# First LayerNorm of the next batch: the normalising step moves from the Vector engine to GpSimd

A Trainium2 kernel in raw Bass, reviewed for correctness before it was run.

## The reference

~~~python
import numpy as np
import jax
import jax.numpy as jnp
def _softmax(x, axis=-1):
    return jax.nn.softmax(x, axis=axis)
def _gelu(x):
    return jax.nn.gelu(x, approximate=True)
def _silu(x):
    return jax.nn.silu(x)
def _sigmoid(x):
    return jax.nn.sigmoid(x)
def _layernorm(x, axis=-1, eps=1e-05):
    m = jnp.mean(x, axis=axis, keepdims=True)
    v = jnp.var(x, axis=axis, keepdims=True)
    return (x - m) / jnp.sqrt(v + eps)
def _scatter_add(tgt, idx, src, axis=0):
    return tgt.at[idx].add(src)
def _segment_sum(src, seg, n):
    return jax.ops.segment_sum(src, seg, n)
kernel_name = 'mk_flamingo_gated_d1_seqx_r2_4d1db9'
def setup_inputs(seed: int=0):
    np.random.seed(seed)
    _w = jnp.asarray
    def _rec_inputs():
        import jax
        import jax.numpy as jnp
        _rk = jax.random.key(seed)
        x = -0.0002928 + 1 * jax.random.normal(jax.random.fold_in(_rk, 1), (8, 512, 512), jnp.float32)
        _lenS = 512 - jax.random.randint(jax.random.fold_in(_rk, 7), (8,), 0, max(1, 512 // 4) + 1, jnp.int32)
        _lenS2 = 512 - jax.random.randint(jax.random.fold_in(_rk, 8), (8,), 0, max(1, 512 // 4) + 1, jnp.int32)
        _ctx_1024P = jax.random.normal(jax.random.fold_in(_rk, 11), (8, 16, 512), jnp.float32)
        _ctx_1024c = jax.random.dirichlet(jax.random.fold_in(_rk, 511), 0.3 * jnp.ones((16,), jnp.float32), (8, 512))
        _ctx_1024t = jnp.einsum('bsk,bkd->bsd', _ctx_1024c, _ctx_1024P)
        _ctx_1024t = _ctx_1024t * jax.lax.rsqrt(jnp.mean(jnp.square(_ctx_1024t)) + 1e-12) * 0.953939
        ctx_1024 = -1.39393e-06 + 0.999914 * (_ctx_1024t + 0.3 * jax.random.normal(jax.random.fold_in(_rk, 611), (8, 512, 512), jnp.float32))
        _g = jax.random.normal(jax.random.fold_in(_rk, 9001), (2, 1), jnp.float32)
        _g = jnp.sign(_g) * jnp.maximum(jnp.abs(_g), 1.0) + (_g == 0) * 1.0
        g_xattn = _g[0]
        g_ffn = _g[1]
        return (x, ctx_1024, g_xattn, g_ffn)
    x, ctx_1024, g_xattn, g_ffn = _rec_inputs()
    def _L0_xattn_setup():
        import jax, jax.numpy as jnp
        import numpy as np
        import math
        EMBED_DIM = 512
        NUM_HEADS = 16
        HEAD_DIM = EMBED_DIM // NUM_HEADS
        SCALE = math.sqrt(HEAD_DIM)
        key = jax.random.key(seed)
        ks = jax.random.split(key, 12)
        B, S, D = (2, 1024, EMBED_DIM)
        s = 1.0 / math.sqrt(D)
        return {'query': jax.random.normal(ks[0], (B, S, D), jnp.float32), 'key': jax.random.normal(ks[1], (B, S, D), jnp.float32), 'value': jax.random.normal(ks[2], (B, S, D), jnp.float32), 'Wq': jax.random.normal(ks[3], (D, D), jnp.float32) * s, 'bq': jax.random.normal(ks[4], (D,), jnp.float32) * 0.01, 'Wk': jax.random.normal(ks[5], (D, D), jnp.float32) * s, 'bk': jax.random.normal(ks[6], (D,), jnp.float32) * 0.01, 'Wv': jax.random.normal(ks[7], (D, D), jnp.float32) * s, 'bv': jax.random.normal(ks[8], (D,), jnp.float32) * 0.01, 'Wo': jax.random.normal(ks[9], (D, D), jnp.float32) * s, 'bo': jax.random.normal(ks[10], (D,), jnp.float32) * 0.01}
    _L0_xattn_all = _L0_xattn_setup()
    _L0_xattn_in = {k: v for k, v in _L0_xattn_all.items() if k in ('Wq', 'bq', 'Wk', 'bk', 'Wv', 'bv', 'Wo', 'bo')}
    del _L0_xattn_all
    def _L0_ffn_setup():
        import jax, jax.numpy as jnp
        import numpy as np
        import math
        E = 8
        K = 2
        CF = 1.2
        D = 512
        H = 2048
        key = jax.random.key(seed)
        k0, k1, k2, k3 = jax.random.split(key, 4)
        B, T = (8, 1024)
        x_btd = jax.random.normal(k0, (B, T, D), jnp.float32)
        Wr = jax.random.normal(k1, (D, E), jnp.float32) / np.sqrt(D)
        br = jnp.zeros((E,), jnp.float32)
        W1 = jax.random.normal(k2, (E, D, H), jnp.float32) / np.sqrt(D)
        b1 = jnp.zeros((E, H), jnp.float32)
        W2 = jax.random.normal(k3, (E, H, D), jnp.float32) / np.sqrt(H)
        b2 = jnp.zeros((E, D), jnp.float32)
        return dict(x_btd=x_btd, Wr=Wr, br=br, W1=W1, b1=b1, W2=W2, b2=b2)
    _L0_ffn_all = _L0_ffn_setup()
    _L0_ffn_in = {k: v for k, v in _L0_ffn_all.items() if k in ('Wr', 'br', 'W1', 'b1', 'W2', 'b2')}
    del _L0_ffn_all
    return {'x': x, 'ctx_1024': ctx_1024, 'g_xattn': g_xattn, 'g_ffn': g_ffn, 'L0_xattn_Wq': _L0_xattn_in['Wq'], 'L0_xattn_bq': _L0_xattn_in['bq'], 'L0_xattn_Wk': _L0_xattn_in['Wk'], 'L0_xattn_bk': _L0_xattn_in['bk'], 'L0_xattn_Wv': _L0_xattn_in['Wv'], 'L0_xattn_bv': _L0_xattn_in['bv'], 'L0_xattn_Wo': _L0_xattn_in['Wo'], 'L0_xattn_bo': _L0_xattn_in['bo'], 'L0_ffn_Wr': _L0_ffn_in['Wr'], 'L0_ffn_br': _L0_ffn_in['br'], 'L0_ffn_W1': _L0_ffn_in['W1'], 'L0_ffn_b1': _L0_ffn_in['b1'], 'L0_ffn_W2': _L0_ffn_in['W2'], 'L0_ffn_b2': _L0_ffn_in['b2']}
def reference(x, ctx_1024, g_xattn, g_ffn, L0_xattn_Wq, L0_xattn_bq, L0_xattn_Wk, L0_xattn_bk, L0_xattn_Wv, L0_xattn_bv, L0_xattn_Wo, L0_xattn_bo, L0_ffn_Wr, L0_ffn_br, L0_ffn_W1, L0_ffn_b1, L0_ffn_W2, L0_ffn_b2):
    import jax
    import jax.numpy as jnp
    def _L0_xattn_ref(query, key, value, Wq, bq, Wk, bk, Wv, bv, Wo, bo):
        import jax, jax.numpy as jnp
        import numpy as np
        import math
        EMBED_DIM = 512
        NUM_HEADS = 16
        HEAD_DIM = EMBED_DIM // NUM_HEADS
        SCALE = math.sqrt(HEAD_DIM)
        B, S, D = query.shape
        H, Hd = (NUM_HEADS, HEAD_DIM)
        def proj(x, W, b):
            return (x @ W.T + b).reshape(B, S, H, Hd).transpose(0, 2, 1, 3)
        Q = proj(query, Wq, bq)
        K = proj(key, Wk, bk)
        V = proj(value, Wv, bv)
        scores = jnp.einsum('bhqd,bhkd->bhqk', Q, K) / SCALE
        attn = jax.nn.softmax(scores, axis=-1)
        out = jnp.einsum('bhqk,bhkd->bhqd', attn, V)
        out = out.transpose(0, 2, 1, 3).reshape(B, S, D)
        return out @ Wo.T + bo
    def _L0_ffn_ref(x_btd, Wr, br, W1, b1, W2, b2):
        import jax, jax.numpy as jnp
        import numpy as np
        import math
        E = 8
        K = 2
        CF = 1.2
        D = 512
        H = 2048
        B, T, Dm = x_btd.shape
        N = B * T
        x = x_btd.reshape(N, Dm)
        cap = int(math.ceil(CF * N / E))
        probs = jax.nn.softmax(x @ Wr + br, axis=-1)
        gates, ids = jax.lax.top_k(probs, K)
        flat_ids = ids.reshape(-1)
        flat_g = gates.reshape(-1)
        M = N * K
        order = jnp.lexsort((-flat_g, flat_ids))
        s_ids = flat_ids[order]
        s_tok = (order // K).astype(jnp.int32)
        s_g = flat_g[order]
        counts = jnp.bincount(flat_ids, length=E)
        starts = jnp.concatenate([jnp.zeros((1,), counts.dtype), jnp.cumsum(counts)[:-1]])
        rank = jnp.arange(M) - starts[s_ids]
        valid = rank < cap
        pos = jnp.where(valid, s_ids * cap + rank, E * cap)
        disp_tok = jnp.zeros((E * cap + 1,), jnp.int32).at[pos].set(s_tok)[:E * cap]
        disp_g = jnp.zeros((E * cap + 1,), x.dtype).at[pos].set(s_g)[:E * cap]
        xg = x[disp_tok].reshape(E, cap, Dm)
        h = jax.nn.silu(jnp.einsum('ecd,edh->ech', xg, W1) + b1[:, None, :])
        out = jnp.einsum('ech,ehd->ecd', h, W2) + b2[:, None, :]
        gated = out * disp_g.reshape(E, cap, 1)
        y = jnp.zeros((N, Dm), x.dtype).at[disp_tok].add(gated.reshape(E * cap, Dm))
        return y.reshape(B, T, Dm)
    x = x + jnp.tanh(g_xattn[0]) * _L0_xattn_ref(_layernorm(x, axis=-1), ctx_1024, ctx_1024, L0_xattn_Wq, L0_xattn_bq, L0_xattn_Wk, L0_xattn_bk, L0_xattn_Wv, L0_xattn_bv, L0_xattn_Wo, L0_xattn_bo)
    x = x + jnp.tanh(g_ffn[0]) * _L0_ffn_ref(_layernorm(x, axis=-1), L0_ffn_Wr, L0_ffn_br, L0_ffn_W1, L0_ffn_b1, L0_ffn_W2, L0_ffn_b2)
    return x
_drawn_inputs = setup_inputs
def setup_inputs(seed=0):
    import zlib
    import numpy as np
    out = dict(_drawn_inputs(seed))
    spreads = {'L0_ffn_br': (0.0, 0.1), 'L0_ffn_b1': (0.0, 0.376), 'L0_ffn_b2': (0.0, 0.1)}
    factors = {'L0_xattn_bq': 22.62, 'L0_xattn_bk': 64.0, 'L0_xattn_bv': 5.125, 'L0_xattn_bo': 5.907}
    for name, (base, spread) in spreads.items():
        noise = np.random.default_rng([zlib.crc32(name.encode()), seed]).standard_normal(out[name].shape)
        drawn = base * np.exp(spread * noise) if base else spread * noise
        out[name] = jnp.asarray(drawn.astype(out[name].dtype))
    for name, factor in factors.items():
        out[name] = (out[name] * factor).astype(out[name].dtype)
    return out
~~~

## The kernel before

This version passed the check below.

Parts that the change does not touch are left out, as marked.

~~~python
import math
from contextlib import ExitStack
import concourse.bass as bass
from concourse import mybir
B, S, D = 8, 512, 512
H, HD = 16, 32
E, F = 8, 2048
N = B * S
CAP = math.ceil(1.2 * N / E)
P = 128
KT = D // P
NT = N // P
NG = H // 4
MT = F // P
C = 5
CP = CAP // C
assert C * CP == CAP and CP <= P
EPS = 1e-5
SX = 16.0
SW = 256.0
SQ = 16.0
SA = 64.0
f32, f16, bf16, i32 = mybir.dt.float32, mybir.dt.float16, mybir.dt.bfloat16, mybir.dt.int32
ALU = mybir.AluOpType
ACT = mybir.ActivationFunctionType
AX = mybir.AxisListType
SP_HEADS, POOL_HEADS = (0, 1), (2, 3)
HOT = 8
VP = 5
Y_BANK = (4, 5, 4, 5, 4)
NQ = 8
QK_ORDER = [("q", 0), ("k", 0), ("q", 1), ("q", 2), ("q", 3), ("k", 1), ("k", 2), ("k", 3)]
UNITS = 4 * NG
LAG_B, LAG_C = 6, 7
SLOTS = UNITS + LAG_C
LN_SLOT = LAG_B
V_HALF = ((0, 0), (1, 1), (3, 3), (4, 5))
V_SLOT = [last for _, last in V_HALF]
X2T_SLOT, LG_SLOT = 2, 4
GROUP_END = [LAG_C + 4 * g + 3 for g in range(NG)]
GROUP_NORM = [t + 3 if t < UNITS else min(t + 2, SLOTS) for t in GROUP_END]
# ... lines 42 to 57 left out
def layer_kernel(nc, x, ctx_in, g_x, g_f, Wq, bq, Wk, bk, Wv, bv, Wo, bo, Wr, br, W1, b1, W2, b2, out):
    x2_split = nc.dram_tensor("x2_split", (N, 2 * D), f16, kind="Internal").ap()
# ... lines 60 to 65 left out
    with stack:
        def sem(name):
            return stack.enter_context(nc.semaphore(name))
        def holder(es):
            return lambda name, shape, dt: es.enter_context(nc.sbuf_tensor(name, shape, dt))
# ... lines 71 to 76 left out
        psum = stack.enter_context(nc.psum_tensor("psum", [P, 8, 512], f32))
# ... lines 78 to 87 left out
        minus_half = sb("minus_half", [P, 1], f32)
        xin = sb("xin", [P, KT, D], f32)
        cin = sb("cin", [P, KT, D], f32)
        xn = sb("xn", [P, KT, D], f32)
        xres = sb("xres", [P, KT, D], f32)
        x2n = sb("x2n", [P, KT, D], f32)
# ... lines 94 to 108 left out
        stats = sb("stats", [P, 2, KT, 6], f32)
        mv = sb("mv", [P, 2, KT, 2], f32)
        var_eps = sb("var_eps", [P, 2, KT], f32)
        rstd = sb("rstd", [P, 2, KT], f32)
        att.close()
        ffn = ExitStack()
# ... lines 115 to 167 left out
        RING = (0, 1, 2, 4)
# ... lines 169 to 249 left out
        ln_var = [sem("ln1_var"), sem("ln2_var")]
        ln_rstd = [sem("ln1_rstd"), sem("ln2_rstd")]
        xn_ready, x2n_ready = sem("xn_ready"), sem("x2n_ready")
        act_hi = sem("act_hi")
        qk32_ready, qk_split = sem("qk32_ready"), sem("qk_split")
# ... lines 255 to 277 left out
        PARTS = ((0, 0), (0, 1), (1, 0))
        ROWS = (("hi", "lo", "hi"), ("hi", "hi", "lo"))
        CHUNKS = ((0, 308), (308, CAP))
        def settle(eng):
            eng.sem_inc(settled, 1)
        def stack_heads(eng, n, m0, m1, signal, heads=range(4)):
# ... lines 284 to 302 left out
        def _(sp):
            sp.dma_start(xin[:, :, :], x_b[0]).then_inc(x_in, 16)
            raw = [pt[:, 0:2].rearrange("p a b s -> p (a b) s"), pt[:, 2:4].rearrange("p a b s -> p (a b) s"),
                   v32[:, :, :], xres[:, :, :]]
# ... lines 307 to 323 left out
            def store_rows(b):
                for tt in range(KT):
                    copied(sp, use_before, ("o", tt), b)
                    settle(sp)
                    sp.dma_start(out_b[b - 1, tt], xres[:, tt, :]).then_inc(x1_stored, 16)
                for tt in range(KT):
                    sp.wait_ge(x2hl_ready, KT * b + (tt + 1 - KT))
                    settle(sp)
                    sp.dma_start(x2_b[b - 1, tt], x2hl[:, tt, :]).then_inc(x2_stored, 16)
            def batch(b, first, last):
                if not last:
                    sp.wait_ge(xn_ready, KT * b + KT)
                    settle(sp)
                    sp.dma_start(xin[:, :, :], x_b[b + 1]).then_inc(x_in, 16)
                    sp.wait_ge(act_hi, 2 * KT * b + 2 * KT)
                    settle(sp)
                    sp.dma_start(cin[:, :, :], c_b[b + 1]).then_inc(c_in, 16)
                sp.wait_ge(norm_done, NG * b)
                settle(sp)
                sp.wait_ge(qk_split, NQ * b + 1)
                stack_heads(sp, 0, 0, 1, [stk_q0] * 4)
                sp.wait_ge(qk_split, NQ * b + 2)
                stack_heads(sp, 1, 0, 1, stk_k0)
                sp.wait_ge(qk_split, NQ * b + 5)
                stack_heads(sp, 0, 1, KT, [stk_rest] * 4)
                sp.wait_ge(qk_split, NQ * b + 8)
                stack_heads(sp, 1, 1, KT, [stk_rest] * 4, SP_HEADS)
                for g in range(NG):
                    copied(sp, use, ("mT", g), b)
                    for part in range(2):
                        dst = stk[96 + part:97 + part, 0, 4 * g:4 * g + 4, :].rearrange("o h (t q) -> o (h t) q", q=P)
                        sp.dma_start(dst, mrow[:, g, part, :]).then_inc(mrow_in[g], 16)
                    if g == 0:
                        if not first:
                            store_rows(b)
                            sp.wait_ge(x1_stored, 16 * KT * b)
                            sp.wait_ge(x2n_ready, KT * b)
                        settle(sp)
                        sp.dma_start(xres[:, :, :], x_b[b]).then_inc(xres_in, 16)
            batch(0, True, False)
            with sp.Fori(1, B - 1) as b:
                batch(b, False, False)
            batch(B - 1, False, True)
            store_rows(B)
            attention_over(sp)
            sp.dma_start(b1_rows[:, :], b1.rearrange("e (m p) -> (e m) p", p=P)).then_inc(b1_in, 16)
            def chunk(n, i, src, parts):
                if not (isinstance(n, int) and n < 2):
                    sp.wait_ge(chunk_split, 4 * n - 4)
                dst = stage[:, i % 2, :].rearrange("p (k d) -> p k d", k=parts)
                sp.dma_start(dst, src.rearrange("(k p) d -> p k d", p=P)).then_inc(chunk_in[i % 2], 16)
            def w1_chunks(e):
                for i in range(4):
                    chunk(8 * e + i, i, W1[e, i * P:(i + 1) * P, :], 1)
            w1_chunks(0)
            def expert(e, last):
                sp.wait_ge(y_biased, C * e)
                sp.dma_start(b2b[:, :], b2[bass.ds(e, 1), :].to_broadcast((CP, D))).then_inc(b2_in, 16)
                for i in range(4):
                    chunk(8 * e + 4 + i, i, W2[e, i * 4 * P:(i + 1) * 4 * P, :], 4)
                if not last:
                    w1_chunks(e + 1)
            expert(0, False)
            with sp.Fori(1, E - 1) as e:
                expert(e, False)
            expert(E - 1, True)
        @block.gpsimd
        def _(pool):
            g = nc.gpsimd
            g.memset(ident[:, :], 0.0).then_inc(ident_zero, 1)
            g.memset(ones32[:, :], 1.0).then_inc(consts_ready, 1)
            g.memset(minus_half[:, :], -0.5).then_inc(consts_ready, 1)
            g.memset(x2n[:, :, :], 0.0).then_inc(consts_ready, 1)
            pool.wait_ge(ident_zero, 1)
            g.affine_select(out=ident[:, :], in_=ident[:, :], compare_op=ALU.not_equal, fill=1.0, base=0,
                            pattern=[[-1, P]], channel_multiplier=1).then_inc(consts_ready, 1)
            g.iota(first8[:, :], pattern=[[-1, E]], channel_multiplier=0, base=E,
                   allow_small_or_imprecise_dtypes=True).then_inc(consts_ready, 1)
            pool.wait_ge(consts_ready, 5)
            def inverse_deviation(which, tt, n):
                pool.wait_ge(ln_mv[which], n + 1)
                settle(pool)
                g.tensor_scalar(var_eps[:, which, tt:tt + 1], mv[:, which, tt, 1:2], EPS, 1.0 / SX ** 2,
                                ALU.add, ALU.mult).then_inc(ln_var[which], 1)
                pool.wait_ge(ln_var[which], n + 1)
                g.tensor_tensor(rstd[:, which, tt:tt + 1], var_eps[:, which, tt:tt + 1], minus_half[:, :],
                                ALU.pow).then_inc(ln_rstd[which], 1)
            for tt in range(KT):
                inverse_deviation(0, tt, tt)
            def batch(b, last):
                heads_stacked(pool, b)
                for i, (which, m) in enumerate(QK_ORDER):
                    n = "qk".index(which)
                    pool.wait_ge(qk32_ready, NQ * b + i + 1)
                    copied(pool, use, ("qk", i), b)
                    g.tensor_tensor(qks[:, n, 1, m, :], qk32[:, i % 4, :], qks[:, n, 0, m, :],
                                    ALU.subtract).then_inc(qk_split, 1)
                pool.wait_ge(qk_split, NQ * b + NQ)
                settle(pool)
                stack_heads(g, 1, 1, KT, [stk_rest_pool] * 4, POOL_HEADS)
                if not last:
                    for tt in range(KT):
                        inverse_deviation(0, tt, KT * b + (KT + tt))
                pool.wait_ge(xres_in, 16 * b + 16)
                pool.wait_ge(tgbo_ready, 1)
                for tt in range(KT):
                    g.tensor_tensor(xres[:, tt, :], xres[:, tt, :], tgbo[:, :], ALU.add).then_inc(xres_biased, 1)
                for gr in range(NG):
                    pool.wait_ge(norm_done, NG * b + gr + 1)
                    pool.wait_ge(a_ready, NG * b + gr)
                    settle(pool)
                    g.tensor_scalar(a32[:, :], t32[:, :], SA, bias[:, 8 + gr:9 + gr], ALU.mult, ALU.add).then_inc(a32_ready, 1)
                    pool.wait_ge(a32_ready, NG * b + gr + 1)
                    pool.wait_ge(a_hi, NG * b + gr + 1)
                    g.tensor_tensor(aT[:, 1, gr, :], a32[:, :], aT[:, 0, gr, :], ALU.subtract).then_inc(a_ready, 1)
                for tt in range(KT):
                    inverse_deviation(1, tt, KT * b + tt)
            batch(0, False)
            with pool.Fori(1, B - 1) as b:
                batch(b, False)
            batch(B - 1, True)
            attention_over(pool)
            iota = dict(base=0, allow_small_or_imprecise_dtypes=True)
            g.memset(tri[:, :], 1.0).then_inc(r_consts, 1)
            g.memset(reset[:, :], 1.0).then_inc(r_consts, 1)
            g.iota(tok[:, :], pattern=[[P, NT]], channel_multiplier=1, **iota).then_inc(r_consts, 1)
            g.iota(c_row[:, :], pattern=[[1, C]], channel_multiplier=0, **iota).then_inc(r_consts, 1)
            g.iota(iota_p[:, :], pattern=[[1, CP]], channel_multiplier=0, **iota).then_inc(r_consts, 1)
            g.memset(ones[:, :], 1.0).then_inc(r_consts, 1)
            g.iota(tile_no[:, :], pattern=[[1, NT]], channel_multiplier=0, **iota).then_inc(r_consts, 1)
            g.iota(row_no[:, :], pattern=[[0, NT]], channel_multiplier=1, **iota).then_inc(r_consts, 1)
            g.memset(bit_f[:, :, :], float(1 << BITS - 2)).then_inc(r_consts, 1)
            for k in range(3):
                g.memset(bits_i[:, k, :], (k + 1) << BITS - 2).then_inc(r_consts, 1)
                g.memset(cand[:, k, :], (k + 1) << BITS - 2).then_inc(r_consts, 1)
            g.memset(tau[:, :], 0).then_inc(r_consts, 1)
            g.tensor_copy(ident16[:, :], ident[:, :]).then_inc(r_consts, 1)
            pool.wait_ge(r_consts, 17)
            for k, numbers in enumerate((tile_no, row_no)):
                g.tensor_copy(parts[:, :, :, k], numbers[:, :].rearrange("p (o t) -> p o t", o=1).to_broadcast(
                    (P, E, NT))).then_inc(r_consts, 1)
            g.affine_select(out=tri[:, :], in_=tri[:, :], compare_op=ALU.is_gt, fill=0.0, base=0,
                            pattern=[[1, P]], channel_multiplier=-1).then_inc(r_consts, 1)
            g.memset(reset[:, :].rearrange("p (e t) -> p e t", e=E)[:, :, 0:1], 0.0).then_inc(r_consts, 1)
            def gather(n):
                pool.wait_ge(tab_read, 3 * n + 3)
                pool.wait_ge(xgT_full, 8 * n)
                settle(pool)
                for c in range(C):
                    g.indirect_dma_start(
                        out=xg[:, c, :], out_offset=None, in_=x2_split[:, :],
                        in_offset=bass.IndirectOffsetOnAxis(ap=idx_new[:, c:c + 1], axis=0)).then_inc(xg_in, 16)
            for i in range(4):
                pool.wait_ge(chunk_hi, i + 1)
                pool.wait_ge(stage_scaled, i + 1)
                for q in range(4):
                    cols = slice(q * F // 4, (q + 1) * F // 4)
                    g.tensor_tensor(w1[:, 1, i, cols], stage[:, i % 2, cols], w1[:, 0, i, cols],
                                    ALU.subtract).then_inc(chunk_split, 1)
            pool.wait_ge(r_step, R_KEEP)
            pool.wait_ge(r_tanh, 1)
            gate = r["g"][:, :].rearrange("p (e t) -> p e t", e=E)
            gate_steps = [0]
            def step(instruction):
                instruction.then_inc(gate_step, 1)
                gate_steps[0] += 1
                pool.wait_ge(gate_step, gate_steps[0])
            step(g.tensor_tensor(r["g"][:, :], r["g"][:, :], r["keep"][:, :], ALU.mult))
            step(g.tensor_scalar(r["g"][:, :], r["g"][:, :], tgf[:, 1:2], None, ALU.mult))
            for k in range(2, VP):
                step(g.tensor_copy(parts[:, :, :, k], gate))
                if k < VP - 1:
                    step(g.tensor_tensor(gate, gate, parts[:, :, :, k], ALU.subtract))
            assert gate_steps[0] == GATE_STEPS
            gather(0)
            def expert(e, last):
                for m in range(MT):
                    pool.wait_ge(h_hi, MT * e + m + 1)
                    g.tensor_tensor(hT[:, 1, m, :], h32[:, m % 4, :], hT[:, 0, m, :], ALU.subtract).then_inc(h_ready, 1)
                if not last:
                    gather(e + 1)
                for c in range(C):
                    pool.wait_ge(y_ready, C * e + c + 1)
                    if c == 0:
                        pool.wait_ge(y_added, 16 * C * e)
                    settle(pool)
                    g.indirect_dma_start(
                        out=out_rows, out_offset=bass.IndirectOffsetOnAxis(ap=idx_now[:, c:c + 1], axis=0),
# ... lines 512 to 518 left out
        def _(act):
# ... lines 520 to 539 left out
            def router_copy(where, b, slot):
# ... lines 541 to 544 left out
                def logits():
                    ps, read = filled(act, where, "lg_parts", b)
                    s.activation(lg_parts[:, :], ps, ACT.Copy).then_inc(read, 1)
                    ps, read = filled(act, where, "lg", b)
                    settle(act)
                    s.activation(lg[:, slot, :], ps[:, 0:KT * E], ACT.Copy).then_inc(read, 1)
                return rows, logits
# ... lines 552 to 562 left out
                for t in range(SLOTS + 1):
                    if t in V_SLOT:
                        ps, read = filled(act, use, ("v", V_SLOT.index(t)), b)
                        s.activation(v32[:, V_SLOT.index(t), :], ps, ACT.Copy, scale=1.0 / (SX * SW)).then_inc(read, 1)
                    if t == X2T_SLOT:
                        rows()
                    if t == LG_SLOT:
                        logits()
                    u = t - LAG_B
                    for hf in range(2):
                        if 0 <= u < UNITS:
                            act.wait_ge(pv_done, UNITS * b + max(u - 1, 0))
                            bank, _ = use(("ST", u, hf), b)
                            _, read = filled(act, use, ("ST", u, hf), b)
                            s.activation(pt[:, (2 * u + hf) % 4, :, :], psum[:, bank:bank + 2, :], ACT.Exp,
                                         scale=1.0 / (math.sqrt(HD) * SQ * SQ)).then_inc(read, 1)
                    if t in GROUP_END[:-1]:
                        gr = GROUP_END.index(t)
                        act.wait_ge(pv_done, UNITS * b + 4 * gr + 4)
                        act.wait_ge(norm_done, NG * b + gr)
                        s.activation(osum[:, :, :], psum[:, 6:8, :], ACT.Copy).then_inc(osum_ready, 1)
                    if t in GROUP_NORM:
                        gr = GROUP_NORM.index(t)
                        act.wait_ge(norm_done, NG * b + gr + 1)
                        s.activation(aT[:, 0, gr, :], t32[:, :], ACT.Identity, scale=SA,
                                     bias=bias[:, 8 + gr:9 + gr]).then_inc(a_hi, 1)
            batch(0, False)
            with act.Fori(1, B - 1) as b:
                batch(b, False)
            batch(B - 1, True)
            rows, logits = router_copy(post, 0, B)
            rows()
            logits()
            attention_over(act)
            act.wait_ge(r_in, 32)
            s.activation(tgf[:, 1:2], tgf[:, 0:1], ACT.Tanh).then_inc(r_tanh, 1)
            ps, read = filled(act, post, "b1")
            s.activation(b1c[:, :, :], ps[:, 0:P].rearrange("p (e m) -> p e m", e=E), ACT.Copy).then_inc(read, 1)
            act.wait_ge(r_step, R_LOGITS)
            s.activation(r["prob"][:, :], r["prob"][:, :], ACT.Exp).then_inc(r_exp, 1)
            def split_chunk(n, i, which):
                act.wait_ge(chunk_in[i % 2], 8 * n + 16 - 8 * (i % 2))
                dst = w1[:, 0, i, :] if which == 1 else w2[:, 0, 4 * i:4 * i + 4, :].rearrange("p k d -> p (k d)")
                s.activation(dst, stage[:, i % 2, :], ACT.Copy, scale=SW).then_inc(chunk_hi, 1)
            for i in range(4):
                split_chunk(i, i, 1)
                act.wait_ge(chunk_hi, i + 1)
                s.activation(stage[:, i % 2, :], stage[:, i % 2, :], ACT.Copy, scale=SW).then_inc(stage_scaled, 1)
            copied(act, post, "b1")
            def expert(e, last):
                for m in range(MT):
                    act.wait_ge(h_ready, MT * e + max(m - 3, 0))
                    for ch, (c0, c1) in enumerate(CHUNKS):
                        act.wait_ge(h_full, 2 * MT * e + 2 * m + ch + 1)
                        settle(act)
                        s.activation(h32[:, m % 4, c0:c1], psum[:, (2 * m + ch) % 4, 0:c1 - c0], ACT.Silu,
                                     scale=1.0 / (SX * SW), bias=b1c[:, e, m:m + 1]).then_inc(h_read, 1)
                    if m % 4 == 0:
                        act.wait_ge(y_full, C * e)
                        split_chunk(8 * e + 4 + m // 4, m // 4, 2)
                if not last:
                    for i in range(4):
                        split_chunk(8 * e + 8 + i, i, 1)
            expert(0, False)
            with act.Fori(1, E - 1) as e:
                expert(e, False)
            expert(E - 1, True)
        @block.vector
        def _(dve):
            v = nc.vector
            v.memset(wr[:, :, :], 0.0).then_inc(wr_zero, 1)
            dve.wait_ge(consts_ready, 4)
            v.reduce_sum(pick[:, :], ident[:, :].rearrange("p (k e) -> p e k", e=32)[:, 0:E, :], AX.X).then_inc(pick_ready, 1)
            def norm_stats(which, tt, n, src):
                v.bn_stats(stats[:, which, tt, :], src).then_inc(ln_stats[which], 1)
                dve.wait_ge(ln_stats[which], n + 1)
                settle(dve)
                v.bn_aggr(mv[:, which, tt, :], stats[:, which, tt, :]).then_inc(ln_mv[which], 1)
            def normalise(which, tt, n, src, dst, done):
                dve.wait_ge(ln_rstd[which], n + 1)
                v.tensor_scalar(dst, src, mv[:, which, tt, 0:1], rstd[:, which, tt:tt + 1],
                                ALU.subtract, ALU.mult).then_inc(done, 1)
            def first_norm(b, tt):
                if tt < KT:
                    norm_stats(0, tt, KT * b + tt, xin[:, tt, :])
                if tt > 0:
                    normalise(0, tt - 1, KT * b + (tt - 1), xin[:, tt - 1, :], xn[:, tt - 1, :], xn_ready)
            dve.wait_ge(x_in, 16)
            for tt in range(KT + 1):
                first_norm(0, tt)
            def inputs_split(b, n, kt):
                if not (isinstance(b, int) and b == 0):
                    ps, _ = filled(dve, act_use, ("actT", n, kt), b)
                    v.tensor_scalar(actT[:, n, 0, kt, :], ps, (1.0, SX)[n], None, ALU.mult).then_inc(act_hi, 1)
                dve.wait_ge(act_hi, 2 * KT * b + (KT * n + kt + 1))
                ps, read = read_by_last(act_use, ("actT", n, kt), b)
                v.scalar_tensor_tensor(actT[:, n, 1, kt, :], ps, (1.0, SX)[n], actT[:, n, 0, kt, :],
                                       ALU.mult, ALU.subtract).then_inc(read, 1)
            for n in range(4):
                for kt in range(KT):
                    dve.wait_ge(w_hi, KT * n + kt + 1)
                    ps, read = read_by_last(pre, ("w", n, kt))
                    v.scalar_tensor_tensor(wT[:, n, 1, kt, :], ps, SW, wT[:, n, 0, kt, :],
                                           ALU.mult, ALU.subtract).then_inc(read, 1)
                if n < 2:
                    for kt in range(KT):
                        inputs_split(0, n, kt)
            dve.wait_ge(tgbo_ready, 2)
            v.memset(stk[96:98, 1, :, :], SQ * SQ).then_inc(k_ones, 1)
            def batch(b, last):
                def maxima(t, qts):
                    if t < UNITS:
                        for qt in qts:
                            ps, read = filled(dve, use, ("S", t, qt), b)
                            v.reduce_max(mx[:, KT * t + qt:KT * t + qt + 1], ps, AX.X).then_inc(read, 1)
                def reciprocals(g, quarters):
                    if g < NG - 1:
                        dve.wait_ge(osum_ready, (NG - 1) * b + g + 1)
                        sums = osum[:, 1, :]
                    else:
                        dve.wait_ge(pv_done, UNITS * b + UNITS)
                        dve.wait_ge(norm_done, NG * b + g)
                        sums = psum[:, 7, :]
                    for i in quarters:
                        v.reciprocal(osum[:, 1, i * P:(i + 1) * P], sums[:, i * P:(i + 1) * P]).then_inc(rinv_done, 1)
                for t in range(SLOTS + 1):
                    maxima(t, (0, 1))
                    if t % 4 == 0 and 4 <= t <= UNITS:
                        g = t // 4 - 1
                        ps, read = filled(dve, use, ("mT", g), b)
                        dve.wait_ge(mrow_in[g], 32 * b)
                        v.tensor_scalar(mrow[:, g, 0, :], ps[0:16, 0:P], -1.0 / SQ ** 2, None, ALU.mult).then_inc(mrow_hi, 1)
                        dve.wait_ge(mrow_hi, NG * b + g + 1)
                        v.scalar_tensor_tensor(mrow[:, g, 1, :], ps[0:16, 0:P], -1.0 / SQ ** 2, mrow[:, g, 0, :],
                                               ALU.mult, ALU.subtract).then_inc(read, 1)
                    maxima(t, (2, 3) if t % 4 else (3, 2))
                    if not last:
                        for i in act_tiles(t):
                            inputs_split(b + 1, i // KT, i % KT)
                    for g in range(NG):
                        for quarter in range(4):
                            if t == min(GROUP_END[g] + max(quarter, 1), GROUP_NORM[g]):
                                reciprocals(g, (quarter,))
                    if t in GROUP_NORM:
                        g = GROUP_NORM.index(t)
                        dve.wait_ge(rinv_done, KT * (NG * b + g + 1))
                        dve.wait_ge(a_hi, NG * b + g)
                        dve.wait_ge(a32_ready, NG * b + g)
                        v.tensor_tensor(t32[:, :], osum[:, 0, :] if g < NG - 1 else psum[:, 6, :], osum[:, 1, :],
                                        ALU.mult).then_inc(norm_done, 1)
                    if not last:
                        if LN_SLOT <= t <= LN_SLOT + KT:
                            if t == LN_SLOT:
                                dve.wait_ge(x_in, 16 * b + 32)
                            first_norm(b + 1, t - LN_SLOT)
                dve.wait_ge(xres_biased, KT * b + KT)
                dve.wait_ge(x2_stored, 16 * KT * b)
                for tt in range(KT):
                    ps, read = filled(dve, use, ("o", tt), b)
                    v.scalar_tensor_tensor(xres[:, tt, :], ps, tg[:, 2:3], xres[:, tt, :], ALU.mult, ALU.add).then_inc(read, 1)
                    copied(dve, use, ("o", tt), b)
                    norm_stats(1, tt, KT * b + tt, xres[:, tt, :])
                for tt in range(KT):
                    normalise(1, tt, KT * b + tt, xres[:, tt, :], x2n[:, tt, :], x2n_ready)
                for tt in range(KT):
                    dve.wait_ge(x2n_ready, KT * b + tt + 1)
                    v.tensor_copy(x2hl[:, tt, 0:D], x2n[:, tt, :]).then_inc(x2_hi, 1)
                    dve.wait_ge(x2_hi, KT * b + tt + 1)
                    v.tensor_tensor(x2hl[:, tt, D:2 * D], x2n[:, tt, :], x2hl[:, tt, 0:D],
                                    ALU.subtract).then_inc(x2hl_ready, 1)
            batch(0, False)
            with dve.Fori(1, B - 1) as b:
                batch(b, False)
            batch(B - 1, True)
            attention_over(dve)
            dve.wait_ge(r_in, 32)
            dve.wait_ge(consts_ready, 5)
            steps = [0]
            def step(instruction):
                instruction.then_inc(r_step, 1)
                steps[0] += 1
                dve.wait_ge(r_step, steps[0])
            def by_token(a):
                return a.rearrange("p (t e) -> p t e", e=E)
            def by_expert(a):
                return a.rearrange("p (e t) -> p e t", e=E)
            def over_e(a):
                return a.rearrange("p (t o) -> p t o", o=1).to_broadcast((P, NT, E))
            def over_t(a):
                return a.rearrange("p (e o) -> p e o", o=1).to_broadcast((P, E, NT))
            def each_tile(a):
                return a.rearrange("p (o e) -> p o e", o=1).to_broadcast((P, NT, E))
            prob, hot1, score, hot2 = (by_token(r[n][:, :]) for n in ("prob", "hot1", "score", "hot2"))
            logits = lg[:, 1:, :].rearrange("p b (t e) -> p (b t) e", e=E)
            step(v.scalar_tensor_tensor(prob, logits, 1.0 / SX, each_tile(brb[:, :]), ALU.mult, ALU.add))
            step(v.reduce_max(rs["m1"][:, :], prob, AX.X))
            step(v.tensor_tensor(prob, prob, over_e(rs["m1"][:, :]), ALU.subtract))
            assert steps[0] == R_LOGITS
            dve.wait_ge(r_exp, 1)
            step(v.reduce_sum(rs["z"][:, :], prob, AX.X))
            step(v.reciprocal(rs["rz"][:, :], rs["z"][:, :]))
            step(v.tensor_tensor(prob, prob, over_e(rs["rz"][:, :]), ALU.mult))
            def highest(src, best, hot_out, first):
                step(v.reduce_max(best, src, AX.X))
                step(v.tensor_tensor(score, src, over_e(best), ALU.is_equal))
                step(v.tensor_tensor(score, score, each_tile(first8[:, :]), ALU.mult))
                step(v.reduce_max(first, score, AX.X))
                step(v.tensor_tensor(hot_out, score, over_e(first), ALU.is_equal))
            highest(prob, rs["p1"][:, :], hot1, rs["s1"][:, :])
            step(v.scalar_tensor_tensor(score, hot1, -4.0, prob, ALU.mult, ALU.add))
            step(v.tensor_copy(by_token(r["cmp"][:, :]), score))
            highest(by_token(r["cmp"][:, :]), rs["p2"][:, :], hot2, rs["s2"][:, :])
            step(v.tensor_tensor(hot1, hot1, hot2, ALU.add))
            step(v.tensor_tensor(prob, prob, hot1, ALU.mult))
            g_t = by_expert(r["g"][:, :]).rearrange("p e t -> p t e")
            step(v.scalar_tensor_tensor(g_t, hot1, -1.0, prob, ALU.add, ALU.add))
            gate, cmp = by_expert(r["g"][:, :]), by_expert(r["cmp"][:, :])
            def find_bits(i, k):
                def done(n):
                    dve.wait_ge(bit_step, UNROLL * R_BIT * i + (R_BIT * k + n))
                v.tensor_tensor(cmp3[:, :, :, :], r["g"][:, :].rearrange("p (o e t) -> p o e t", o=1, e=E).to_broadcast((P, 3, E, NT)),
                                cand[:, :, :].bitcast(f32).rearrange("p k (e o) -> p k e o", o=1).to_broadcast((P, 3, E, NT)),
                                ALU.is_ge).then_inc(bit_step, 1)
                done(1)
                with nc.allow_low_precision(reason="counts up to NT, exact in bfloat16"):
                    v.reduce_sum(cnt3[:, :], cmp3[:, :, :, :].rearrange("p k e t -> p (k e) t"), AX.X).then_inc(cnt_ready, 1)
                v.tensor_scalar(bits_i[:, :, :], bits_i[:, :, :], 2, None, ALU.logical_shift_right).then_inc(bit_step, 1)
                dve.wait_ge(cnt_summed, UNROLL * i + (k + 1))
                v.scalar_tensor_tensor(reach[:, :, :], psum[:, 1, 0:3 * E].rearrange("p (k e) -> p k e", e=E), CAP - 0.5,
                                       bit_f[:, :, :], ALU.is_ge, ALU.mult).then_inc(bit_step, 1)
                done(3)
                with nc.allow_low_precision(reason="0 to 3 times a power of two, an exact int32"):
                    v.reduce_sum(add_i[:, :], reach[:, :, :].rearrange("p k e -> p e k"), AX.X).then_inc(bit_step, 1)
                v.tensor_scalar(bit_f[:, :, :], bit_f[:, :, :], 0.25, None, ALU.mult).then_inc(bit_step, 1)
                done(5)
                v.tensor_tensor(tau[:, :], tau[:, :], add_i[:, :], ALU.bitwise_or).then_inc(bit_step, 1)
                done(6)
# ... lines 800 to 814 left out
            def count_before(n):
                dve.wait_ge(r_sum, 2 * n + 2)
                step(v.tensor_tensor_scan(r["inc"][:, :], reset[:, :], psum[:, 3, 0:E * NT], 0.0, ALU.mult, ALU.add))
                step(v.tensor_tensor(r["before"][:, :], r["inc"][:, :], psum[:, 3, 0:E * NT], ALU.subtract))
                step(v.tensor_tensor(r["before"][:, :], r["before"][:, :], psum[:, 2, 0:E * NT], ALU.add))
            assert steps[0] == R_EQ
# ... lines 821 to 834 left out
            step(v.tensor_scalar(c_of[:, :, :], pos, (1.0 - CP) / 2, 1.0 / CP, ALU.add, ALU.mult))
            step(v.tensor_scalar(c_of[:, :, :], c_of[:, :, :], WHOLE, WHOLE, ALU.add, ALU.subtract))
            step(v.scalar_tensor_tensor(slot_p[:, :, :], c_of[:, :, :], -float(CP), pos, ALU.mult, ALU.add))
            def take_expert(n):
# ... lines 839 to 860 left out
            def split_quarter(n, i, q, which):
# ... lines 862 to 864 left out
                part = [w1[:, j, i, cols] if which == 1 else w2[:, j, 4 * i + q, :] for j in range(2)]
                v.scalar_tensor_tensor(part[1], stage[:, i % 2, cols], SW, part[0], ALU.mult, ALU.subtract).then_inc(chunk_split, 1)
            def copy_rows(n, i):
                dve.wait_ge(xgT_full, 8 * n + i + 1)
# ... lines 869 to 916 left out
        def _(pe):
# ... lines 918 to 933 left out
            def inputs_transposed(b, n, kt):
                if kt == 0:
                    pe.wait_ge(*((xn_ready, KT * b + KT), (c_in, 16 * b + 16))[n])
                dst, full = claim(pe, act_use, ("actT", n, kt), b)
                transposes(dst, [(xn, cin)[n][:, tt, kt * P:(kt + 1) * P] for tt in range(KT)]).then_inc(full, 1)
            for n in range(4):
                pe.wait_ge(w_in[n], 16)
# ... lines 941 to 1188 left out
BITS = 30
WHOLE = 1.5 * 2 ** 23
UNROLL = 3
R_BIT = 7
GATE_STEPS = 7
R_CONSTS = 21
R_LOGITS = 3
R_EQ = 24
R_KEEP = R_EQ + 6
_INS = ["x", "ctx_1024", "g_xattn", "g_ffn", "L0_xattn_Wq", "L0_xattn_bq", "L0_xattn_Wk", "L0_xattn_bk",
        "L0_xattn_Wv", "L0_xattn_bv", "L0_xattn_Wo", "L0_xattn_bo", "L0_ffn_Wr", "L0_ffn_br",
        "L0_ffn_W1", "L0_ffn_b1", "L0_ffn_W2", "L0_ffn_b2"]
def kernel(**inputs):
# ... lines 1202 to 1207 left out
    for name in _INS:
        a = _np.ascontiguousarray(inputs[name])
        arrays[f"in_{name}_dram"] = a
        args.append(nc.dram_tensor(f"in_{name}_dram", a.shape, _mybir.dt.from_np(a.dtype), kind="ExternalInput").ap())
    args.append(nc.dram_tensor("out_0_dram", (B, S, D), _mybir.dt.float32, kind="ExternalOutput").ap())
# ... lines 1213 to 1216 left out
~~~

## The change

While one batch runs attention, the next batch's input is normalised. The Vector engine keeps `bn_stats` and `bn_aggr`. GpSimd, which already computes the inverse deviation, now also performs the subtract-and-multiply that writes `xn` and increments `xn_ready`. This takes four 512-wide operations and four cross-engine waits per batch off the Vector engine in the attention slots; the prologue for batch 0 stays on the Vector engine.

~~~diff
--- before.py
+++ after.py
@@ -422,9 +422,14 @@
                 settle(pool)
                 stack_heads(g, 1, 1, KT, [stk_rest_pool] * 4, POOL_HEADS)
                 if not last:
                     for tt in range(KT):
-                        inverse_deviation(0, tt, KT * b + (KT + tt))
+                        n = KT * b + (KT + tt)
+                        inverse_deviation(0, tt, n)
+                        pool.wait_ge(ln_rstd[0], n + 1)
+                        settle(pool)
+                        g.tensor_scalar(xn[:, tt, :], xin[:, tt, :], mv[:, 0, tt, 0:1], rstd[:, 0, tt:tt + 1],
+                                        ALU.subtract, ALU.mult).then_inc(xn_ready, 1)
                 pool.wait_ge(xres_in, 16 * b + 16)
                 pool.wait_ge(tgbo_ready, 1)
                 for tt in range(KT):
                     g.tensor_tensor(xres[:, tt, :], xres[:, tt, :], tgbo[:, :], ALU.add).then_inc(xres_biased, 1)
@@ -641,16 +646,14 @@
             def normalise(which, tt, n, src, dst, done):
                 dve.wait_ge(ln_rstd[which], n + 1)
                 v.tensor_scalar(dst, src, mv[:, which, tt, 0:1], rstd[:, which, tt:tt + 1],
                                 ALU.subtract, ALU.mult).then_inc(done, 1)
-            def first_norm(b, tt):
-                if tt < KT:
-                    norm_stats(0, tt, KT * b + tt, xin[:, tt, :])
-                if tt > 0:
-                    normalise(0, tt - 1, KT * b + (tt - 1), xin[:, tt - 1, :], xn[:, tt - 1, :], xn_ready)
             dve.wait_ge(x_in, 16)
             for tt in range(KT + 1):
-                first_norm(0, tt)
+                if tt < KT:
+                    norm_stats(0, tt, tt, xin[:, tt, :])
+                if tt > 0:
+                    normalise(0, tt - 1, tt - 1, xin[:, tt - 1, :], xn[:, tt - 1, :], xn_ready)
             def inputs_split(b, n, kt):
                 if not (isinstance(b, int) and b == 0):
                     ps, _ = filled(dve, act_use, ("actT", n, kt), b)
                     v.tensor_scalar(actT[:, n, 0, kt, :], ps, (1.0, SX)[n], None, ALU.mult).then_inc(act_hi, 1)
@@ -710,12 +713,12 @@
                         dve.wait_ge(a32_ready, NG * b + g)
                         v.tensor_tensor(t32[:, :], osum[:, 0, :] if g < NG - 1 else psum[:, 6, :], osum[:, 1, :],
                                         ALU.mult).then_inc(norm_done, 1)
                     if not last:
-                        if LN_SLOT <= t <= LN_SLOT + KT:
+                        if LN_SLOT <= t < LN_SLOT + KT:
                             if t == LN_SLOT:
                                 dve.wait_ge(x_in, 16 * b + 32)
-                            first_norm(b + 1, t - LN_SLOT)
+                            norm_stats(0, t - LN_SLOT, KT * b + (KT + t - LN_SLOT), xin[:, t - LN_SLOT, :])
                 dve.wait_ge(xres_biased, KT * b + KT)
                 dve.wait_ge(x2_stored, 16 * KT * b)
                 for tt in range(KT):
                     ps, read = filled(dve, use, ("o", tt), b)
~~~

## The check

The check is the build for the chip, then a run in the instruction-level simulator with its race detector on. The run must end, and the outputs must be finite and agree with the reference within bounds. The ways it can end:

A. it passes
B. a data race: two accesses to the same memory (SBUF, PSUM or DRAM) that nothing orders, a PSUM bank conflict among them
C. a semaphore race: a wait that different increments can meet, or an increment or clear that is not ordered with a wait and can change what the wait sees
D. deadlock or hang: instructions wait on each other for ever, whether the build finds the cycle, the simulator stops, or the run times out
E. NaN or inf turns up in an output or on the way
F. wrong values: finite, but they differ from the reference by more than the check allows
G. a read of memory that was never written or still holds another tile's data, or an access out of bounds
H. the build refuses the kernel: no space, an operand or instruction that the hardware rules do not allow, or a check of the builder such as low-precision accumulation
I. the chip stops the program with an error

## The review, before the run

In batch b, SP loads `xin` for b+1 and DVE computes its statistics in slots 6 to 9. Pool now computes `rstd` and writes `xn`, and PE transposes `xn` later in the same batch. With the DVE waits on `ln_rstd[0]` gone from the batches, every ordering they supplied has to be found elsewhere.

**`xn`, overwritten while PE may still read it.** Pool has no direct wait on PE. PE's transposes of the previous contents increment `full`. For b ≥ 1, DVE waits for that in `inputs_split`, one batch earlier. For batch 0 the order reaches DVE through `dve.wait_ge(act_hi, ...)`. DVE issues `bn_aggr(...).then_inc(ln_mv[which], 1)` only afterwards, and Pool starts with `pool.wait_ge(ln_mv[which], n + 1)`. The transitive order holds. PE reads new data only after `xn_ready >= KT*(b+1)+KT`, so all four tiles are written.

**`xin`.** Pool now reads it without waiting on `x_in`. DVE waits `x_in >= 16*b+32` before the first `bn_stats`, and `ln_mv` carries that order to Pool. The next load overwrites `xin` only after SP's `sp.wait_ge(xn_ready, KT * b + KT)`. Those increments now follow Pool's reads, and they follow the `bn_stats` reads through `ln_stats` and `ln_mv`.

**`mv[:, 0]` and `stats[:, 0]`, rewritten one batch later.** This place deserves the least trust, because DVE no longer waits for `ln_rstd[0]` here. The replacement chain is Pool's read of `mv`, then `xn_ready`, SP's wait, the `xin` DMA, `x_in`, DVE's wait, and the new `bn_stats` and `bn_aggr`. For b=0, Pool's four increments bring `xn_ready` to 8. SP in batch 1 waits for 8 and loads. DVE in batch 1 waits for `x_in >= 48`, which is the third load. DVE also waits on `xres_biased` at the end of each batch, which Pool increments after the normalising loop. `stats` is covered by the same two paths.

**`rstd` and `var_eps`.** Pool is now both writer and reader in the batches. The added `pool.wait_ge(ln_rstd[0], n + 1)` orders write before read. The Trainium skill's "GPSIMD Engine Reference" says consecutive Pool instructions are no barrier between cores; here the wait exists and the partitions match anyway. Reuse a batch later is ordered through `xn_ready`, `x_in` and `ln_mv`. DVE's prologue reads of `rstd` precede Pool's batch-0 writes by the same route.

**Semaphore counts.** `xn_ready` gets 4 from DVE in the prologue and 4 from Pool in each of batches 0 to 6, so 32 in all; the last PE wait is 32. Two engines increment it, but the fifth increment, Pool's first, needs `ln_mv[0] >= 5`. That needs the second `xin` load, which SP issues only after `xn_ready >= 4`. PE's wait for 4 also precedes it, through the transposes DVE consumes. No wait can be met by the wrong increments. `ln_stats` and `ln_mv` indices are unchanged: `KT * b + (KT + t - LN_SLOT)` equals the old `KT * (b + 1) + tt`. DVE may run up to four `ln_mv` counts ahead of Pool, which is harmless for ordered increments from one engine.

**Deadlock.** The only new wait on Pool is on its own `ln_rstd[0]`. Before the change DVE already needed Pool's `ln_rstd` by slot 10 to release PE, so the dependency of `xn_ready` on Pool is not new. Shortening the slot range to `t < LN_SLOT + KT` drops only the old tail normalise. Pool's later work on `norm_done` starts at slot 13, after the statistics of slot 9.

**Lost side ordering.** DVE's next Pool-dependent writes, to `t32`, keep their own `a32_ready` waits, and the statistics of `which=1` keep their `ln_rstd[1]` waits.

**Operands and numerics.** Pool already uses pointer scalars in either position (`tgf[:, 1:2]`, `bias[:, 8 + gr:9 + gr]`). Both scalars here are f32 `[P, 1]`, all operands are in SBUF, and the two operations are the ones DVE ran.

**Memory reuse after `att.close()`.** The last Pool write to `xn` is in batch 6, and batch 7 synchronises Pool with the other engines many times.

Chances: A 89%, B 4%, C 2%, D 2%, E 0.5%, F 1%, G 0.5%, H 1%, I 0%.

Forecast: A

## The result

The version passed the check.

## Which parts matter

Each of these was run through the same check:

- the change without its part at lines 426 to 426 (from `inverse_deviation(0, tt, KT * b + (KT + tt))`) of the kernel before: deadlocked ("DeadlockException: Deadlock detected! / simulate(): machine quiescent with 12 timeline(s) still parked — deadlock: /   core 0 I-149: parked on SemWait { wait: SyncWait { sync_type: semaphore, id: 140, ant_name: Some("xn_ready"), wait_mode: sem_ge_reg, wait_value: None, wait_reg: Some("SP_tmp_146") }, receive_overhead_ns: 0 }")
- the change without its part at lines 645 to 652 (from `def first_norm(b, tt):`) of the kernel before: passed the check

## Why

The version passed with the race detector on. The change gives `xn` a new writer in the batches and removes DVE's wait on `ln_rstd[0]` there, so each order that wait supplied needs a replacement.

**`mv[:, 0]`, the riskiest place.** Before, DVE wrote `mv` and read its mean in `normalise`, and Pool read its variance. Now Pool reads both in the batches and DVE overwrites them a batch later.
- Pool's reading instruction carries `.then_inc(xn_ready, 1)`.
- SP waits `sp.wait_ge(xn_ready, KT * b + KT)` before it loads `xin`.
- DVE waits `dve.wait_ge(x_in, 16 * b + 32)` before the next `bn_stats`.

With b = 1, SP needs `xn_ready` at 8, which is four prologue increments and four from Pool in batch 0. DVE needs `x_in` at 48, the third load, which SP issues only after that 8. Had the increment sat on `inverse_deviation` instead, SP could have reloaded `xin` while Pool still read it, and this chain to `mv` would no longer have covered Pool's read (not run).

**`xn` under PE.** In the lines shown Pool has no direct wait on PE for `xn`. It starts from `pool.wait_ge(ln_mv[which], n + 1)`. DVE signals that only after passing the waits in `inputs_split` for the previous contents. The helper bodies behind `filled` and the batch 0 increments of `act_hi` are left out, so that link rests partly on the passing run.

**`xin`.** Pool has no wait on `x_in`. DVE's wait, then `bn_stats` and `bn_aggr`, then `ln_mv` carry the order to Pool.

**`rstd`.** In the batches, writer and reader of `rstd[:, 0]` are now both Pool. The new `pool.wait_ge(ln_rstd[0], n + 1)` stands between them. What the check says without that line is not run.

**Counts.** `xn_ready` receives four from the DVE prologue and four from Pool in each of batches 0 to 6, 32 in all. The new index on DVE, `KT * b + (KT + t - LN_SLOT)`, equals the old `KT * (b + 1) + tt`. An index short by one would have left `bn_aggr` without a wait on its own `bn_stats` (not run).

**No cycle.** Pool's new work needs DVE's statistics, finished in slot 9. Pool's next wait on a semaphore shown to come from DVE is on `norm_done`, first given in slot 13. DVE needs `xres_biased`, which Pool gives after normalising, only after its slots. Inside the slots DVE also depends on Pool's later work: through `a32_ready` from slot 17 on, and through PE, whose transposes for the next batch wait on `xn_ready`. The slots of those tiles (`act_tiles`) are left out, but before the change DVE itself gave the last `xn_ready` in slot 10, so its waits for them came later than the statistics.

**The runs with a part left out.** With Pool's new lines left out, DVE no longer normalises inside the batches and nobody replaces it. In code order DVE's prologue gives four increments, which meets SP's wait in `batch(0, True, False)`. The loop's first trip, b = 1, then needs 8. The message names `xn_ready`, `sem_ge_reg` and `SP_tmp_146`, which fits SP's wait in that loop. It is a missing producer, not a circle of waits. The Pool lines are therefore essential.

With the `first_norm` part left out the version passed: the prologue then calls the old helper, which issues the same instructions in the same order. That part is a tidy-up.

**Not settled.** The slot-range part was not left out alone. No run measures whether the move saves time.

## On a chip

Nothing shown ran on a chip, so real timing and Pool's arithmetic there stay open. The Trainium skill's "GPSIMD Engine Reference" says consecutive Pool instructions do not order its cores, but the code has a wait on `ln_rstd[0]`, and each core reads `rstd` only in the partitions it wrote itself.

## The review in hindsight

The review forecast a pass, and it passed. The deciding step was to treat `mv` as a buffer whose reader had moved to another engine and to follow `xn_ready`, the `xin` load and `x_in` back to DVE with numbers (8 and 48). The semaphore suspicion was answered by the step that the fifth `xn_ready` increment, Pool's first, needs `ln_mv[0] >= 5` and so SP's wait for 4, with the total of 32 matching the last PE wait. The deadlock suspicion was answered by noting that the dependence of `xn_ready` on Pool was not new, and by the slot comparison (9 against 13). The run without Pool's lines agrees: without those increments the run deadlocks on `xn_ready`.

One step was thinner than its wording. "Pool already uses pointer scalars in either position" cites two Pool instructions that each take one pointer scalar; Pool taking two in one instruction is not shown before the change. The passing check covers it.

## What to carry to other kernels

When a step moves to another engine, list every wait the old engine loses and find, for each buffer it read or wrote, another chain that orders the next overwrite. Count the completion semaphore over all trips: in the run without the new producer, only the prologue's four increments remained and the run deadlocked. On GpSimd, keep a wait between an instruction and a dependent one; the Trainium skill's "GPSIMD Engine Reference" asks for it where a different core wrote the partitions that are read.
